# Linear-attention transformer layer with normalizations and a ReLU feed-forward block

A Trainium2 kernel in raw Bass, and a series of changes to it. Each change is traced through the code, then its result is given.

The kernel processes eight batches of 1024 rows as sixteen groups of 512 rows, in a software pipeline of steps -2 to 17 in which step n handles the feed-forward of group n, the attention output of group n+1, the load and transpose of group n+2 and the final norms of groups n-1 and n-2. For each batch the tensor engine forms a Gram matrix of `X[slot]`, and the tensor, vector, gpsimd and scalar engines turn it into one projection matrix `P_sb` that replaces the per-row attention. The sync queue refills the two `X` slots and stores the two `res` halves, while constants and weights come in over the sync, scalar and gpsimd queues. All ordering between engines and queues is by counting semaphores, with the expected counts in the pipeline computed from the step or batch number. Steps 2 to 9 run in a loop of two trips of four steps, and the other steps are unrolled.

## The inputs

The reference program's inputs, by name, type and shape:

~~~text
L0_attn_x: float32 [8, 1024, 128]
L0_attn_Wq: float32 [128, 128]
L0_attn_bq: float32 [128]
L0_attn_Wk1: float32 [128, 128]
L0_attn_bk1: float32 [128]
L0_attn_Wk2: float32 [128, 128]
L0_attn_bk2: float32 [128]
L0_attn_Wv1: float32 [128, 128]
L0_attn_bv1: float32 [128]
L0_attn_Wv2: float32 [128, 128]
L0_attn_bv2: float32 [128]
L0_attn_g1: float32 [16]
L0_attn_g2: float32 [16]
L0_attn_g3: float32 [16]
L0_attn_g4: float32 [16]
L0_attn_ln_g: float32 [128]
L0_attn_ln_b: float32 [128]
L0_attn_Wo: float32 [128, 128]
L0_attn_bo: float32 [128]
L0_ffn_router_w: float32 [8, 128]
L0_ffn_router_b: float32 [8]
L0_ffn_w1: float32 [8, 128, 512]
L0_ffn_b1: float32 [8, 512]
L0_ffn_w2: float32 [8, 512, 128]
L0_ffn_b2: float32 [8, 128]
L0_ffn_gamma: float32 [128]
L0_ffn_beta: float32 [128]
~~~

## The kernel

This version passes the check below.

~~~python
from contextlib import ExitStack
import concourse.bass as bass
from concourse import mybir
BATCHES, SEQ, C, HEADS, FF = 8, 1024, 128, 16, 512
HEAD = C // HEADS
EPS = 1e-5
TILE = 128
SEQ_TILES = SEQ // TILE
TILES = 4
GROUP = TILES * TILE
SEQ_GROUPS = SEQ // GROUP
GROUPS = BATCHES * SEQ_GROUPS
FCH = FF // 128
XW = C + 2
PERIOD = 4
def build(nc, x, Wq, bq, Wk1, bk1, Wk2, bk2, Wv1, bv1, Wv2, bv2, g1, g2, g3, g4, ln_g, ln_b, Wo, bo,
          w1, b1, w2, b2, gamma, beta, out):
    f32 = mybir.dt.float32
    f32r = mybir.dt.float32r
    ALU = mybir.AluOpType
    ACT = mybir.ActivationFunctionType
    x_v = x.rearrange("b (p t) c -> b p t c", t=SEQ_TILES)
    out_v = out.rearrange("b (p t) c -> b p t c", t=SEQ_TILES)
    ctx = ExitStack()
    with ctx:
        def sb(name, shape, dt=f32):
            return ctx.enter_context(nc.sbuf_tensor(name, shape, dt))
        def bank(name):
            return ctx.enter_context(nc.psum_tensor(name, [128, 512], f32))
        def sem(name):
            return ctx.enter_context(nc.semaphore(name))
        ident = sb("ident", [128, 128])
        ones = sb("ones", [128, 128])
        center = sb("center", [128, 128])
        inv_c = sb("inv_c", [128, 1])
        head_mask = sb("head_mask", [128, 128])
        w_raw = sb("w_raw", [128, 6, 128])
        AqT = sb("AqT", [128, XW])
        A_kv = sb("A_kv", [128, 5, 128])
        WoT = sb("WoT", [128, 128])
        Wog = sb("Wog", [128, 128])
        bv_rows = sb("bv_rows", [128, 3, 128])
        nbv_rows = sb("nbv_rows", [128, 2, 128])
        cols = sb("cols", [128, 4])
        gcols = sb("gcols", [128, 4])
        gmask = sb("gmask", [128, 4, 128])
        lnb_wide = sb("lnb_wide", [128, 128])
        bo_rows = sb("bo_rows", [128, 128])
        u_rows = sb("u_rows", [128, 128])
        w1_sb = sb("w1_sb", [128, FF])
        w1_hi = sb("w1_hi", [128, FF], f32r)
        w1_lo = sb("w1_lo", [128, FF], f32r)
        b1_sb = sb("b1_sb", [128, FCH])
        w2_sb = sb("w2_sb", [128, FCH, C])
        b2_rows = sb("b2_rows", [128, C])
        gamma_rows = sb("gamma_rows", [128, C])
        beta_rows = sb("beta_rows", [128, C])
        eps_col = sb("eps_col", [128, 1])
        warm = sb("warm", [128, 1])
        X = [sb(f"X{i}", [128, SEQ_TILES, XW]) for i in range(2)]
        G_sb = sb("G_sb", [128, XW])
        E_sb = sb("E_sb", [128, 2, 128])
        V_sb = sb("V_sb", [128, 2, 128])
        S_sb = sb("S_sb", [128, 2, 128])
        gv = sb("gv", [128, 2, 128])
        T_sb = sb("T_sb", [128, 2, 128])
        S12 = sb("S12", [128, 128])
        S12g = sb("S12g", [128, 2, 128])
        M_half = sb("M_half", [128, 128])
        M_sb = sb("M_sb", [128, 128])
        PT_sb = sb("PT_sb", [128, XW])
        P_sb = sb("P_sb", [128, XW])
        xT = sb("xT", [128, GROUP])
        zT = sb("zT", [128, GROUP])
        zT_sq = sb("zT_sq", [128, GROUP])
        xu = [sb(f"xu{i}", [128, TILES, C]) for i in range(2)]
        std1 = sb("std1", [128, TILES])
        rstd1 = sb("rstd1", [128, TILES])
        y1 = sb("y1", [128, TILES, C])
        st2 = sb("st2", [128, TILES // 2, 6])
        std2 = sb("std2", [128, TILES])
        rstd2 = sb("rstd2", [128, TILES])
        x1 = sb("x1", [128, TILES, C])
        x1T_hi = sb("x1T_hi", [128, GROUP], f32r)
        x1T_lo = sb("x1T_lo", [128, GROUP], f32r)
        x1b2 = [sb(f"x1b2{i}", [128, TILES, C]) for i in range(2)]
        x1beta = [sb(f"x1beta{i}", [128, TILES, C]) for i in range(2)]
        hT = sb("hT", [128, FCH, GROUP])
        y2 = sb("y2", [128, TILES, C])
        st3 = sb("st3", [128, TILES // 2, 6])
        std3 = sb("std3", [128, TILES])
        rstd3 = sb("rstd3", [128, TILES])
        y2n = sb("y2n", [128, TILES, C])
        y2g = sb("y2g", [128, TILES, C])
        y3 = sb("y3", [128, TILES, C])
        st4 = sb("st4", [128, TILES // 2, 6])
        std4 = sb("std4", [128, TILES])
        rstd4 = sb("rstd4", [128, TILES])
        res = [sb(f"res{i}", [128, TILES, C]) for i in range(2)]
        turn_ps = bank("turn_ps")
        z_ps = bank("z_ps")
        y_ps = bank("y_ps")
        up_ps = [bank("up_ps0"), bank("up_ps1"), bank("up_ps2")]
        down_ps = bank("down_ps")
        prep_ps = bank("prep_ps")
        var_ps = z_ps[:, 0:TILES]
        kv_ps = turn_ps[:, :].rearrange("p (j c) -> p j c", c=128)
        kv_loaded = sem("kv_loaded")
        bv_loaded = sem("bv_loaded")
        bk_loaded = sem("bk_loaded")
        ln_loaded = sem("ln_loaded")
        qo_loaded = sem("qo_loaded")
        attn_rows = sem("attn_rows")
        ffn_rows = sem("ffn_rows")
        x_loaded = [sem("x_loaded0"), sem("x_loaded1")]
        res_free = [sem("res_free0"), sem("res_free1")]
        const_set = sem("const_set")
        consts = sem("consts")
        kv_turned = sem("kv_turned")
        o_turned = sem("o_turned")
        lnb_ready = sem("lnb_ready")
        WoT_ready = sem("WoT_ready")
        A_ready = sem("A_ready")
        nbv_ready = sem("nbv_ready")
        u_done = sem("u_done")
        masks_ready = sem("masks_ready")
        u_ready = sem("u_ready")
        gram_done = sem("gram_done")
        ev_done = sem("ev_done")
        s_done = sem("s_done")
        pt_done = sem("pt_done")
        p_done = sem("p_done")
        xT_done = sem("xT_done")
        z_done = sem("z_done")
        var_done = sem("var_done")
        y_done = sem("y_done")
        x1T_done = sem("x1T_done")
        up_done = sem("up_done")
        down_done = sem("down_done")
        G_out = sem("G_out")
        PT_out = sem("PT_out")
        P_out = sem("P_out")
        xT_out = sem("xT_out")
        z_out = sem("z_out")
        std1_out = sem("std1_out")
        std2_out = sem("std2_out")
        std3_out = sem("std3_out")
        std4_out = sem("std4_out")
        x1hi_out = sem("x1hi_out")
        relu_out = sem("relu_out")
        EV_out = sem("EV_out")
        S_out = sem("S_out")
        w1_split = sem("w1_split")
        x1lo_out = sem("x1lo_out")
        r1_out = sem("r1_out")
        y1_out = sem("y1_out")
        st2_out = sem("st2_out")
        r2_out = sem("r2_out")
        x1_out = sem("x1_out")
        y2_out = sem("y2_out")
        st3_out = sem("st3_out")
        r3_out = sem("r3_out")
        y2n_out = sem("y2n_out")
        st4_out = sem("st4_out")
        r4_out = sem("r4_out")
        res_out = sem("res_out")
        xu_out = sem("xu_out")
        sq_out = sem("sq_out")
        m_step = sem("m_step")
        M_out = sem("M_out")
        x1b2_out = sem("x1b2_out")
        x1beta_out = sem("x1beta_out")
        y2g_out = sem("y2g_out")
        y3_out = sem("y3_out")
        def wait(eng, s, value):
            if isinstance(value, int) and value <= 0:
                return
            eng.wait_ge(s, value)
        def two(stats, k):
            return stats[:, :, k:6:3]
        def pairs(t, i):
            return t[:, 2 * i:2 * i + 2, :].rearrange("p t c -> p c t")
        def column(v):
            return v.rearrange("(p o) -> p o", o=1)
        def spread(v):
            return v.rearrange("(o c) -> o c", o=1).to_broadcast([128, C])
        def rows(t, n=TILES):
            return t.unsqueeze(1).to_broadcast([128, n, 128])
        def prepare(eng, b1_):
            wait(eng, S_out, b1_)
            wait(eng, pt_done, b1_ - 1)
            k = (b1_ - 1) * 4
            eng.tensor_tensor(gv[:, :, :], V_sb[:, :, :], gmask[:, 0:2, :], ALU.mult).then_inc(m_step, 1)
            eng.tensor_tensor(S12[:, :], S_sb[:, 0, :], S_sb[:, 1, :], ALU.mult).then_inc(m_step, 1)
            wait(eng, m_step, k + 2)
            eng.tensor_tensor(T_sb[:, :, :], S_sb[:, :, :], gv[:, :, :], ALU.mult).then_inc(m_step, 1)
            eng.tensor_tensor(S12g[:, :, :], rows(S12[:, :], 2), gmask[:, 2:4, :], ALU.mult).then_inc(m_step, 1)
            wait(eng, m_step, k + 4)
            eng.tensor_tensor(M_half[:, :], T_sb[:, 0, :], T_sb[:, 1, :], ALU.add).then_inc(M_out, 1)
            wait(eng, M_out, b1_ * 2 - 1)
            eng.tensor_tensor(M_sb[:, :], M_half[:, :], S12g[:, 0, :], ALU.add).then_inc(M_out, 1)
        class Step:
            def __init__(self, c, i=None):
                self.c, self.i = c, i
                self.s = c % PERIOD
                self.n = c if i is None else i * PERIOD + c
                def has(k):
                    return i is not None or 0 <= c + k < GROUPS
                self.cur, self.prev, self.prev2 = has(0), has(-1), has(-2)
                self.nxt, self.nxt2 = has(1), has(2)
                self.prep = c % 2 == 0 and has(2)
                self.gram = c % 2 == 1 and has(3)
            def seq(self, k):
                q = (self.c + k) // SEQ_GROUPS
                return q if self.i is None else self.i * (PERIOD // SEQ_GROUPS) + q
            def slot(self, k):
                return ((self.s + k) // SEQ_GROUPS) % 2
            def loads(self, k):
                q = (self.c + k) // PERIOD + 1
                return 16 * q if self.i is None else (self.i + q) * 16
        def run_steps(eng, body):
            first, loops = 2, (GROUPS - 5) // PERIOD
            for c in range(-2, first):
                body(Step(c))
            with eng.Fori(0, loops) as i:
                for c in range(first, first + PERIOD):
                    body(Step(c, i))
            for c in range(first + loops * PERIOD, GROUPS + 2):
                body(Step(c))
        ATTN_ROWS = 16 * (4 + 1)
        FFN_ROWS = 16 * 6
        block = ctx.enter_context(nc.Block())
        @block.sync
        def _(sp):
            def load_x(b, slot):
                sp.dma_start(X[slot][:, :, 0:C], x_v[b, :, :, :]).then_inc(x_loaded[slot], 16)
            for g in range(SEQ_GROUPS):
                sp.sem_inc(res_free[g], 16)
            load_x(0, 0)
            for i, w in enumerate((Wv1, Wv2, Wk1, Wk2)):
                sp.dma_start(w_raw[:, i, :], w[:, :]).then_inc(kv_loaded, 16)
            for i, v in enumerate((bv1, bv2, bv1)):
                sp.dma_start(bv_rows[:, i, :], spread(v)).then_inc(bv_loaded, 16)
            for dst, v in ((cols[:, 0:1], bk1), (cols[:, 1:2], bk2)):
                sp.dma_start(dst, column(v)).then_inc(bk_loaded, 16)
            for i, w in enumerate((Wo, Wq)):
                sp.dma_start(w_raw[:, 4 + i, :], w[:, :]).then_inc(qo_loaded, 16)
            load_x(1, 1)
            def pair(b, last):
                for k in range(2):
                    if not last:
                        wait(sp, xu_out, (b + k) * 2 + 2)
                        wait(sp, xT_done, (b + k) * 2 + 2)
                        sp.dma_start(X[k][:, :, 0:C],
                                     x_v[b + (k + 2), :, :, :] if isinstance(b, int) else
                                     x_v[bass.ds(b + (k + 2), 1), :, :, :].rearrange("o p t c -> (o p) t c")
                                     ).then_inc(x_loaded[k], 16)
                    for g in range(SEQ_GROUPS):
                        n = (b + k) * 2 + g
                        wait(sp, res_out, n + 1)
                        o = (out_v[b + k, :, :, :] if isinstance(b, int) else
                             out_v[bass.ds(b + k, 1), :, :, :].rearrange("o p t c -> (o p) t c"))
                        sp.dma_start(o[:, g * TILES:(g + 1) * TILES, :], res[g][:, :, :]).then_inc(res_free[g], 16)
            with sp.Fori(0, BATCHES // 2 - 1) as i:
                pair(i * 2, False)
            pair(BATCHES - 2, True)
            for g in range(SEQ_GROUPS):
                sp.wait_ge(res_free[g], 16 * (BATCHES + 1))
        @block.gpsimd
        def _(pool):
            pool.memset(ident[:, :], 0.0).then_inc(const_set, 1)
            pool.memset(head_mask[:, :], 1.0).then_inc(const_set, 1)
            pool.wait_ge(const_set, 1)
            pool.affine_select(out=ident[:, :], in_=ident[:, :], compare_op=ALU.not_equal, fill=1.0, base=0,
                               pattern=[[-1, 128]], channel_multiplier=1).then_inc(consts, 1)
            for i in range(2):
                pool.memset(X[i][:, :, C:C + 1], 1.0)
                pool.memset(X[i][:, :, C + 1:XW], 0.0)
            pool.memset(ones[:, :], 1.0)
            pool.memset(center[:, :], -1.0 / C)
            pool.memset(inv_c[:, :], 1.0 / C)
            pool.memset(eps_col[:, :], EPS)
            pool.memset(AqT[:, C + 1:XW], 0.0).then_inc(consts, 1)
            pool.wait_ge(const_set, 2)
            blocks = head_mask[:, :].rearrange("p (h j) -> p h j", j=HEAD)
            pool.affine_select(out=blocks, in_=blocks, compare_op=ALU.is_ge, fill=0.0, base=0,
                               pattern=[[-HEAD, HEADS], [0, HEAD]], channel_multiplier=1).then_inc(const_set, 1)
            pool.wait_ge(const_set, 3)
            pool.affine_select(out=blocks, in_=blocks, compare_op=ALU.is_ge, fill=0.0, base=HEAD - 1,
                               pattern=[[HEAD, HEADS], [0, HEAD]], channel_multiplier=-1).then_inc(consts, 1)
            for i, g in enumerate((g1, g3, g4, g2)):
                pool.dma_start(gcols[:, i:i + 1],
                               g.rearrange("(h o) -> h o", o=1).to_broadcast([HEADS, HEAD])).then_inc(attn_rows, 16)
            pool.dma_start(AqT[:, C:C + 1], column(bq)).then_inc(attn_rows, 16)
            for dst, v in ((b2_rows, b2[0, :]), (beta_rows, beta), (gamma_rows, gamma)):
                pool.dma_start(dst[:, :], spread(v)).then_inc(ffn_rows, 16)
            pool.dma_start(w1_sb[:, :], w1[0, :, :]).then_inc(ffn_rows, 16)
            with nc.allow_non_contiguous_dma(reason="b1 by columns, once"):
                pool.dma_start(b1_sb[:, :], b1[0, :].rearrange("(k p) -> p k", p=128)).then_inc(ffn_rows, 16)
            pool.dma_start(w2_sb[:, :, :], w2[0, :, :].rearrange("(k p) c -> p k c", p=128)).then_inc(ffn_rows, 16)
            pool.wait_ge(masks_ready, 1)
            def body(st):
                n, s = st.n, st.s
                if st.prep and st.c != -2:
                    prepare(pool, st.seq(2) + 1)
                if st.prev and st.c != GROUPS:
                    wait(pool, y2n_out, n)
                    pool.tensor_tensor(y2g[:, :, :], y2n[:, :, :], rows(gamma_rows[:, :]), ALU.mult).then_inc(y2g_out, 1)
                    wait(pool, y2g_out, n)
                    wait(pool, x1beta_out, n)
                    wait(pool, res_out, n - 1)
                    pool.tensor_tensor(y3[:, :, :], y2g[:, :, :], x1beta[(s - 1) % 2][:, :, :], ALU.add).then_inc(y3_out, 1)
                if st.nxt2:
                    m = n + 2
                    slot, g = st.slot(2), s % 2
                    wait(pool, x_loaded[slot], st.loads(2))
                    if st.c == -2:
                        pool.wait_ge(u_ready, 1)
                    wait(pool, y1_out, m - 1)
                    pool.tensor_tensor(xu[s % 2][:, :, :], X[slot][:, g * TILES:(g + 1) * TILES, 0:C],
                                       rows(u_rows[:, :]), ALU.add).then_inc(xu_out, 1)
                if st.nxt:
                    m = n + 1
                    wait(pool, x1_out, m + 1)
                    if st.c == -1:
                        pool.wait_ge(ffn_rows, FFN_ROWS)
                    wait(pool, y2_out, m - 1)
                    pool.tensor_tensor(x1b2[(s + 1) % 2][:, :, :], x1[:, :, :], rows(b2_rows[:, :]), ALU.add).then_inc(x1b2_out, 1)
                    wait(pool, y3_out, m - 1)
                    pool.tensor_tensor(x1beta[(s + 1) % 2][:, :, :], x1[:, :, :], rows(beta_rows[:, :]), ALU.add).then_inc(x1beta_out, 1)
            run_steps(pool, body)
        @block.scalar
        def _(act):
            for dst, v in ((cols[:, 2:3], column(ln_g)), (cols[:, 3:4], column(ln_b)), (bo_rows[:, :], spread(bo))):
                act.dma_start(dst, v).then_inc(ln_loaded, 16)
            act.wait_ge(consts, 2)
            act.activation(warm[:, :], eps_col[:, :], ACT.Sqrt)
            def output_weights():
                act.wait_ge(consts, 2)
                act.wait_ge(ln_loaded, 16 * 3)
                act.activation(lnb_wide[:, :], ones[:, :], ACT.Copy, scale=cols[:, 3:4]).then_inc(lnb_ready, 1)
                act.wait_ge(o_turned, 1)
                act.activation(WoT[:, :], down_ps[:, 0:128], ACT.Copy).then_inc(WoT_ready, 1)
                act.activation(Wog[:, :], down_ps[:, 0:128], ACT.Copy, scale=cols[:, 2:3]).then_inc(WoT_ready, 1)
            def std(src, dst, done, scale):
                act.activation(dst[:, :], src, ACT.Sqrt, bias=eps_col[:, :], scale=scale).then_inc(done, 1)
            def relu(st, k):
                n = st.n
                wait(act, up_done, n * FCH + (k + 1))
                act.activation(hT[:, k, :], up_ps[k % 3][:, :], ACT.Relu, bias=b1_sb[:, k:k + 1]).then_inc(relu_out, 1)
            def body(st):
                n, s = st.n, st.s
                if st.c == -2:
                    act.wait_ge(gram_done, 1)
                    act.activation(G_sb[:, :], prep_ps[:, 0:XW], ACT.Copy).then_inc(G_out, 1)
                    output_weights()
                if st.nxt:
                    m = n + 1
                    wait(act, z_done, m + 1)
                    wait(act, var_done, m)
                    act.activation(zT_sq[:, :], z_ps[:, :], ACT.Square, bias=P_sb[:, C:C + 1]).then_inc(sq_out, 1)
                    wait(act, y_done, m)
                    act.activation(zT[:, :], z_ps[:, :], ACT.Identity, bias=P_sb[:, C:C + 1]).then_inc(z_out, 1)
                if st.cur:
                    if st.c == 0:
                        act.wait_ge(ffn_rows, FFN_ROWS)
                    relu(st, 0)
                if st.prev:
                    wait(act, st3_out, n)
                    std(two(st3, 2), std3, std3_out, 1.0 / C)
                if st.cur:
                    relu(st, 1)
                    relu(st, 2)
                    relu(st, 3)
                if st.nxt:
                    wait(act, var_done, n + 2)
                    wait(act, r1_out, n + 1)
                    std(var_ps, std1, std1_out, 1.0)
                if st.nxt2:
                    m = n + 2
                    wait(act, xT_done, m + 1)
                    wait(act, z_done, m)
                    act.activation(xT[:, :], turn_ps[:, :], ACT.Copy).then_inc(xT_out, 1)
                if st.prep:
                    b = st.seq(2)
                    wait(act, pt_done, b + 1)
                    wait(act, p_done, b)
                    act.activation(PT_sb[:, :], prep_ps[:, 0:XW], ACT.Copy).then_inc(PT_out, 1)
                if st.nxt:
                    wait(act, st2_out, n + 2)
                    wait(act, r2_out, n + 1)
                    std(two(st2, 2), std2, std2_out, 1.0 / C)
                if st.prep:
                    b = st.seq(2)
                    wait(act, p_done, b + 1)
                    wait(act, z_done, b * 2)
                    act.activation(P_sb[:, 0:C + 1], prep_ps[:, 0:C + 1], ACT.Copy).then_inc(P_out, 1)
                if st.gram:
                    b = st.seq(3)
                    wait(act, gram_done, b + 1)
                    wait(act, ev_done, b)
                    wait(act, EV_out, b)
                    act.activation(G_sb[:, :], prep_ps[:, 0:XW], ACT.Copy).then_inc(G_out, 1)
                if st.nxt:
                    m = n + 1
                    wait(act, x1T_done, m + 1)
                    wait(act, up_done, m * FCH)
                    wait(act, x1lo_out, m)
                    act.activation(x1T_hi[:, :], turn_ps[:, :], ACT.Copy).then_inc(x1hi_out, 1)
                if st.prev:
                    wait(act, st4_out, n)
                    std(two(st4, 2), std4, std4_out, 1.0 / C)
            run_steps(act, body)
        @block.vector
        def _(dve):
            dve.wait_ge(consts, 1)
            dve.wait_ge(kv_turned, 1)
            dve.tensor_tensor(A_kv[:, 0:2, :], kv_ps[:, 0:2, :], rows(ident[:, :], 2), ALU.add)
            dve.tensor_tensor(A_kv[:, 2, :], kv_ps[:, 0, :], ident[:, :], ALU.add)
            dve.tensor_tensor(A_kv[:, 3:5, :], kv_ps[:, 2:4, :], rows(ident[:, :], 2), ALU.add).then_inc(A_ready, 1)
            dve.wait_ge(consts, 3)
            dve.tensor_tensor(center[:, :], center[:, :], ident[:, :], ALU.add)
            dve.wait_ge(bv_loaded, 16 * 3)
            dve.tensor_scalar(nbv_rows[:, :, :], bv_rows[:, 1:3, :], float(SEQ), None, ALU.mult).then_inc(nbv_ready, 1)
            def factors():
                dve.wait_ge(attn_rows, ATTN_ROWS)
                for i in range(4):
                    dve.tensor_scalar(gmask[:, i, :], head_mask[:, :], gcols[:, i:i + 1], 1.0 / (SEQ * SEQ), ALU.mult, ALU.mult)
                dve.wait_ge(qo_loaded, 16 * 2)
                dve.tensor_tensor(AqT[:, 0:C], w_raw[:, 5, :], ident[:, :], ALU.add).then_inc(masks_ready, 1)
            def u_row():
                dve.wait_ge(u_done, 1)
                dve.wait_ge(ln_loaded, 16 * 3)
                dve.tensor_tensor(u_rows[:, :], y_ps[:, 0:C], bo_rows[:, :], ALU.add).then_inc(u_ready, 1)
            def stats(t, st, done):
                for i in range(TILES // 2):
                    last = dve.bn_stats(st[:, i, :], pairs(t, i))
                last.then_inc(done, 1)
            def normalize(dst, src, st, rstd, done):
                for t in range(TILES):
                    last = dve.tensor_scalar(dst[:, t, :], src[:, t, :], st[:, t // 2, 3 * (t % 2) + 1:3 * (t % 2) + 2],
                                             rstd[:, t:t + 1], ALU.subtract, ALU.mult)
                last.then_inc(done, 1)
            def body(st):
                n, s = st.n, st.s
                if st.prep:
                    b = st.seq(2)
                    if st.c == -2:
                        dve.wait_ge(nbv_ready, 1)
                    wait(dve, ev_done, b + 1)
                    wait(dve, s_done, b)
                    wait(dve, M_out, b * 2)
                    dve.scalar_tensor_tensor(out=E_sb[:, :, :].rearrange("p j c -> p (j c)"),
                                             in0=bv_rows[:, 0:2, :].rearrange("p j c -> p (j c)"),
                                             scalar=G_sb[:, C:C + 1], in1=prep_ps[:, 0:256],
                                             op0=ALU.mult, op1=ALU.add)
                    dve.tensor_tensor(V_sb[:, :, :].rearrange("p j c -> p (j c)"), prep_ps[:, 256:512],
                                      nbv_rows[:, :, :].rearrange("p j c -> p (j c)"), ALU.add).then_inc(EV_out, 1)
                if st.prev:
                    wait(dve, down_done, n)
                    wait(dve, x1b2_out, n)
                    dve.tensor_tensor(y2[:, :, :], down_ps[:, :].rearrange("p (t c) -> p t c", c=C),
                                      x1b2[(s - 1) % 2][:, :, :], ALU.add).then_inc(y2_out, 1)
                    wait(dve, y2_out, n)
                    stats(y2, st3, st3_out)
                if st.prep:
                    b = st.seq(2)
                    if st.c == -2:
                        dve.wait_ge(bk_loaded, 16 * 2)
                    wait(dve, EV_out, b + 1)
                    wait(dve, s_done, b + 1)
                    for j in range(2):
                        last = dve.scalar_tensor_tensor(out=S_sb[:, j, :], in0=V_sb[:, 1 - j, :],
                                                        scalar=cols[:, j:j + 1],
                                                        in1=prep_ps[:, j * 128:(j + 1) * 128],
                                                        op0=ALU.mult, op1=ALU.add)
                    last.then_inc(S_out, 1)
                if st.c == -2:
                    factors()
                    u_row()
                if st.c == -1:
                    dve.wait_ge(ffn_rows, FFN_ROWS)
                    dve.tensor_copy(w1_hi[:, :], w1_sb[:, :]).then_inc(w1_split, 1)
                    dve.wait_ge(w1_split, 1)
                    dve.tensor_tensor(w1_lo[:, :], w1_sb[:, :], w1_hi[:, :].bitcast(f32), ALU.subtract).then_inc(w1_split, 1)
                if st.prev:
                    wait(dve, std3_out, n)
                    dve.reciprocal(rstd3[:, :], std3[:, :]).then_inc(r3_out, 1)
                    wait(dve, r3_out, n)
                    normalize(y2n, y2, st3, rstd3, y2n_out)
                if st.prev2:
                    wait(dve, std4_out, n - 1)
                    dve.reciprocal(rstd4[:, :], std4[:, :]).then_inc(r4_out, 1)
                    wait(dve, r4_out, n - 1)
                    wait(dve, res_free[s % 2], st.seq(-2) * 16 + 16)
                    normalize(res[s % 2], y3, st4, rstd4, res_out)
                if st.c == -2:
                    dve.wait_ge(masks_ready, 1)
                    prepare(dve, 1)
                if st.nxt:
                    m = n + 1
                    wait(dve, std1_out, m + 1)
                    dve.reciprocal(rstd1[:, :], std1[:, :]).then_inc(r1_out, 1)
                    wait(dve, r1_out, m + 1)
                    wait(dve, y_done, m + 1)
                    wait(dve, xu_out, m + 1)
                    for t in range(TILES):
                        last = dve.scalar_tensor_tensor(out=y1[:, t, :], in0=y_ps[:, t * C:(t + 1) * C],
                                                        scalar=rstd1[:, t:t + 1], in1=xu[(s + 1) % 2][:, t, :],
                                                        op0=ALU.mult, op1=ALU.add)
                    last.then_inc(y1_out, 1)
                    wait(dve, y1_out, m + 1)
                    stats(y1, st2, st2_out)
                if st.nxt:
                    m = n + 1
                    wait(dve, std2_out, m + 1)
                    dve.reciprocal(rstd2[:, :], std2[:, :]).then_inc(r2_out, 1)
                    wait(dve, r2_out, m + 1)
                    wait(dve, x1T_done, m)
                    wait(dve, x1beta_out, m)
                    normalize(x1, y1, st2, rstd2, x1_out)
                if st.c == GROUPS:
                    wait(dve, y2n_out, n)
                    dve.tensor_tensor(y2g[:, :, :], y2n[:, :, :], rows(gamma_rows[:, :]), ALU.mult).then_inc(y2g_out, 1)
                    wait(dve, y2g_out, n)
                    dve.tensor_tensor(y3[:, :, :], y2g[:, :, :], x1beta[(s - 1) % 2][:, :, :], ALU.add).then_inc(y3_out, 1)
                if st.prev:
                    wait(dve, y3_out, n)
                    stats(y3, st4, st4_out)
                if st.nxt:
                    m = n + 1
                    wait(dve, x1hi_out, m + 1)
                    wait(dve, up_done, m * FCH)
                    dve.tensor_tensor(x1T_lo[:, :], turn_ps[:, :], x1T_hi[:, :].bitcast(f32), ALU.subtract).then_inc(x1lo_out, 1)
            run_steps(dve, body)
        @block.tensor
        def _(pe):
            def mm(o, lhsT, rhs, start=True, stop=True, **kw):
                return pe.matmul(o, lhsT, rhs, start=start, stop=stop, **kw)
            def turn_kv():
                pe.wait_ge(consts, 1)
                pe.wait_ge(kv_loaded, 16 * 4)
                for i in range(4):
                    last = pe.transpose(kv_ps[:, i, :], w_raw[:, i, :], ident[:, :])
                last.then_inc(kv_turned, 1)
            def turn_o():
                pe.wait_ge(qo_loaded, 16 * 2)
                pe.transpose(down_ps[:, 0:128], w_raw[:, 4, :], ident[:, :]).then_inc(o_turned, 1)
                pe.wait_ge(lnb_ready, 1)
                pe.wait_ge(WoT_ready, 2)
                mm(y_ps[:, 0:C], lnb_wide[:, :], WoT[:, :]).then_inc(u_done, 1)
            def gram(b1_, m, slot):
                wait(pe, x_loaded[slot], m)
                wait(pe, P_out, b1_ - 1)
                for t in range(SEQ_TILES):
                    last = mm(prep_ps[:, 0:XW], X[slot][:, t, 0:C], X[slot][:, t, :],
                              start=(t == 0), stop=(t == SEQ_TILES - 1))
                last.then_inc(gram_done, 1)
            def up(n, k):
                if isinstance(n, int) and n == 0:
                    pe.wait_ge(w1_split, 2)
                wait(pe, x1hi_out, n + 1)
                if k >= 3:
                    wait(pe, relu_out, n * FCH + (k - 2))
                part = slice(k * 128, (k + 1) * 128)
                mm(up_ps[k % 3][:, :], w1_hi[:, part], x1T_hi[:, :], start=True, stop=False)
                mm(up_ps[k % 3][:, :], w1_lo[:, part], x1T_hi[:, :], start=False, stop=False)
                wait(pe, x1lo_out, n + 1)
                mm(up_ps[k % 3][:, :], w1_hi[:, part], x1T_lo[:, :], start=False, stop=True).then_inc(up_done, 1)
            def attention_matrix(b):
                wait(pe, M_out, (b + 1) * 2)
                mm(prep_ps[:, 0:XW], M_sb[:, :], AqT[:, :], start=True, stop=False)
                mm(prep_ps[:, C:C + 1], S12g[:, 1, :], ones[:, 0:1], start=False, stop=True).then_inc(pt_done, 1)
            def body(st):
                n, s = st.n, st.s
                if st.c == -2:
                    turn_kv()
                    pe.wait_ge(consts, 2)
                    gram(1, 16, 0)
                    pe.wait_ge(A_ready, 1)
                if st.prep:
                    b = st.seq(2)
                    wait(pe, G_out, b + 1)
                    mm(prep_ps[:, 0:256], G_sb[:, 0:C], A_kv[:, 0:2, :].rearrange("p j c -> p (j c)"))
                    mm(prep_ps[:, 256:512], G_sb[:, C:C + 1].to_broadcast([128, 128]),
                       A_kv[:, 1:3, :].rearrange("p j c -> p (j c)")).then_inc(ev_done, 1)
                if st.c == -2:
                    turn_o()
                if st.nxt:
                    m = n + 1
                    wait(pe, xT_out, m + 1)
                    wait(pe, P_out, st.seq(1) + 1)
                    wait(pe, std1_out, m)
                    mm(z_ps[:, :], P_sb[:, 0:C], xT[:, :]).then_inc(z_done, 1)
                if st.cur:
                    up(n, 0)
                    up(n, 1)
                if st.prep:
                    b = st.seq(2)
                    wait(pe, EV_out, b + 1)
                    for j in range(2):
                        last = mm(prep_ps[:, j * 128:(j + 1) * 128], A_kv[:, 3 + j, :], E_sb[:, j, :])
                    last.then_inc(s_done, 1)
                if st.cur:
                    up(n, 2)
                    up(n, 3)
                if st.nxt:
                    m = n + 1
                    wait(pe, z_out, m + 1)
                    wait(pe, sq_out, m + 1)
                    for t in range(TILES):
                        last = mm(z_ps[:, t:t + 1], zT_sq[:, t * TILE:(t + 1) * TILE], inv_c[:, :])
                    last.then_inc(var_done, 1)
                    wait(pe, y1_out, m)
                    for t in range(TILES):
                        last = mm(y_ps[:, t * C:(t + 1) * C], zT[:, t * TILE:(t + 1) * TILE], Wog[:, :])
                    last.then_inc(y_done, 1)
                if st.c == -2:
                    pe.wait_ge(masks_ready, 1)
                if st.c == -1:
                    pe.wait_ge(u_ready, 1)
                if st.nxt2:
                    m = n + 2
                    slot, g = st.slot(2), s % 2
                    wait(pe, x_loaded[slot], st.loads(2))
                    wait(pe, x1lo_out, n + 1)
                    for t in range(TILES):
                        last = pe.transpose(turn_ps[:, t * TILE:(t + 1) * TILE], X[slot][:, g * TILES + t, 0:C], ident[:, :])
                    last.then_inc(xT_done, 1)
                if st.cur:
                    wait(pe, relu_out, n * FCH + FCH)
                    wait(pe, y2_out, n)
                    for t in range(TILES):
                        if t == 2 and st.prep:
                            attention_matrix(st.seq(2))
                        for k in range(FCH):
                            last = mm(down_ps[:, t * C:(t + 1) * C], hT[:, k, t * TILE:(t + 1) * TILE], w2_sb[:, k, :],
                                      start=(k == 0), stop=(k == FCH - 1))
                    last.then_inc(down_done, 1)
                elif st.prep:
                    attention_matrix(st.seq(2))
                if st.prep:
                    b = st.seq(2)
                    wait(pe, PT_out, b + 1)
                    mm(prep_ps[:, 0:C], PT_sb[:, 0:C], center[:, :])
                    mm(prep_ps[:, C:C + 1], center[:, :], PT_sb[:, C:C + 1]).then_inc(p_done, 1)
                if st.gram:
                    gram(st.seq(3) + 1, st.loads(3), st.slot(3))
                if st.nxt:
                    m = n + 1
                    wait(pe, x1_out, m + 1)
                    wait(pe, xT_out, min(n + 3, GROUPS) if isinstance(n, int) else n + 3)
                    for t in range(TILES):
                        last = pe.transpose(turn_ps[:, t * TILE:(t + 1) * TILE], x1[:, t, :], ident[:, :])
                    last.then_inc(x1T_done, 1)
            run_steps(pe, body)
_ATTN = ['x', 'Wq', 'bq', 'Wk1', 'bk1', 'Wk2', 'bk2', 'Wv1', 'bv1', 'Wv2', 'bv2', 'g1', 'g2', 'g3', 'g4',
         'ln_g', 'ln_b', 'Wo', 'bo']
_FFN = ['w1', 'b1', 'w2', 'b2', 'gamma', 'beta']
_INS = ['L0_attn_' + n for n in _ATTN] + ['L0_ffn_' + n for n in _FFN]
def kernel(**inputs):
    import numpy as _np
    import concourse.bacc as _bacc
    from concourse import mybir as _mybir
    from concourse.bass_utils import run_bass_kernel_spmd as _run
    nc = _bacc.Bacc("TRN2", target_bir_lowering=False, num_devices=1)
    arrays, args = {}, []
    for name in _INS:
        a = _np.ascontiguousarray(inputs[name])
        arrays[f"in_{name}"] = a
        args.append(nc.dram_tensor(f"in_{name}", a.shape, _mybir.dt.from_np(a.dtype), kind="ExternalInput").ap())
    out = nc.dram_tensor("out_0", (BATCHES, SEQ, C), _mybir.dt.float32, kind="ExternalOutput").ap()
    build(nc, *args, out)
    r = _run(nc, [arrays], core_ids=[0])
    return r.results[0]["out_0"]
~~~

## The check

Each version is built for the chip and then run in the instruction-level simulator with its race detector on. The run must end, and the outputs must be finite and agree with the reference within bounds. A version can fail by a data race (a PSUM bank conflict among them), a semaphore race, a deadlock, NaN or inf, wrong values, a read of memory that it has not written, or a refusal by the build. The simulator fills memory that was never written with NaN and refuses most reads of bytes that still belong to an earlier tile.

## Change 1, to the kernel above

~~~diff
--- before.py
+++ after.py
@@ -246,24 +246,28 @@
             for i, w in enumerate((Wo, Wq)):
                 sp.dma_start(w_raw[:, 4 + i, :], w[:, :]).then_inc(qo_loaded, 16)
             load_x(1, 1)
-            def pair(b, last):
+            def store(b):
+                for g in range(SEQ_GROUPS):
+                    wait(sp, res_out, b * SEQ_GROUPS + (g + 1))
+                    o = (out_v[b, :, :, :] if isinstance(b, int) else
+                         out_v[bass.ds(b, 1), :, :, :].rearrange("o p t c -> (o p) t c"))
+                    sp.dma_start(o[:, g * TILES:(g + 1) * TILES, :], res[g][:, :, :]).then_inc(res_free[g], 16)
+            def reload(b, slot):
+                wait(sp, xu_out, b * SEQ_GROUPS + SEQ_GROUPS)
+                wait(sp, xT_done, b * SEQ_GROUPS + SEQ_GROUPS)
+                sp.dma_start(X[slot][:, :, 0:C],
+                             x_v[b + 2, :, :, :] if isinstance(b, int) else
+                             x_v[bass.ds(b + 2, 1), :, :, :].rearrange("o p t c -> (o p) t c")
+                             ).then_inc(x_loaded[slot], 16)
+            reload(0, 0)
+            reload(1, 1)
+            store(0)
+            with sp.Fori(0, (BATCHES - 4) // 2) as i:
                 for k in range(2):
-                    if not last:
-                        wait(sp, xu_out, (b + k) * 2 + 2)
-                        wait(sp, xT_done, (b + k) * 2 + 2)
-                        sp.dma_start(X[k][:, :, 0:C],
-                                     x_v[b + (k + 2), :, :, :] if isinstance(b, int) else
-                                     x_v[bass.ds(b + (k + 2), 1), :, :, :].rearrange("o p t c -> (o p) t c")
-                                     ).then_inc(x_loaded[k], 16)
-                    for g in range(SEQ_GROUPS):
-                        n = (b + k) * 2 + g
-                        wait(sp, res_out, n + 1)
-                        o = (out_v[b + k, :, :, :] if isinstance(b, int) else
-                             out_v[bass.ds(b + k, 1), :, :, :].rearrange("o p t c -> (o p) t c"))
-                        sp.dma_start(o[:, g * TILES:(g + 1) * TILES, :], res[g][:, :, :]).then_inc(res_free[g], 16)
-            with sp.Fori(0, BATCHES // 2 - 1) as i:
-                pair(i * 2, False)
-            pair(BATCHES - 2, True)
+                    reload(i * 2 + (k + 2), k)
+                    store(i * 2 + (k + 1))
+            for b in range(BATCHES - 3, BATCHES):
+                store(b)
             for g in range(SEQ_GROUPS):
                 sp.wait_ge(res_free[g], 16 * (BATCHES + 1))
         @block.gpsimd
~~~

The change replaces the sync queue's `pair` helper with separate `store` and `reload` functions and issues the refills of `X` ahead of earlier output stores. Two things are to be checked: whether every `reload` wait on `xu_out` and `xT_done` can be met before any store queued behind it is needed to raise `res_free`, and whether every reader of `X[slot]`, `gram` included, has finished when `reload` overwrites it.

The sync queue runs `reload(0, 0)`, `reload(1, 1)`, `store(0)`, then `reload(b + 1)` ahead of `store(b)` up to b = 4, then stores 5 to 7. `reload(b + 1)` waits for 2b+4 on `xu_out` and `xT_done`, which step 2b+1 gives. Ahead of it, `store(b - 1)` waits for `res_out` at 2b, also from step 2b+1. That step's `normalize` into `res` needs `res_free` at 16b, raised by `store(b - 2)`, earlier still. `store(b)` is first needed in step 2b+4, and the refilled batch b+3 is first read by `gram` in step 2b+3. Every wait points backwards, so no circle forms.

The readers of batch b are gpsimd's two `xu` additions, counted by `xu_out` at 2b+2, and on the tensor engine `gram` and the transposes of groups 2b and 2b+1. `gram` is issued before those transposes. The Trainium skill's page "TensorE: Matmul & The Clock Gate" states that matmuls, which include transposes, complete in program order, so `xT_done` at 2b+2 covers `gram` too. The refill touches idle bytes only.

Verdict: it passes the check.

Result: the version passed the check.

## Change 2, on top of change 1

~~~diff
--- before.py
+++ after.py
@@ -295,7 +295,9 @@
             for i, g in enumerate((g1, g3, g4, g2)):
                 pool.dma_start(gcols[:, i:i + 1],
                                g.rearrange("(h o) -> h o", o=1).to_broadcast([HEADS, HEAD])).then_inc(attn_rows, 16)
-            pool.dma_start(AqT[:, C:C + 1], column(bq)).then_inc(attn_rows, 16)
+            for dst, v in ((cols[:, 0:1], bk1), (cols[:, 1:2], bk2), (AqT[:, C:C + 1], bq), (cols[:, 2:3], ln_g), (cols[:, 3:4], ln_b)):
+                pool.dma_start(dst, column(v)).then_inc(attn_rows, 16)
+            pool.dma_start(bo_rows[:, :], spread(bo)).then_inc(attn_rows, 16)
             for dst, v in ((b2_rows, b2[0, :]), (beta_rows, beta), (gamma_rows, gamma)):
                 pool.dma_start(dst[:, :], spread(v)).then_inc(ffn_rows, 16)
             pool.dma_start(w1_sb[:, :], w1[0, :, :]).then_inc(ffn_rows, 16)
@@ -312,7 +314,6 @@
                     pool.tensor_tensor(y2g[:, :, :], y2n[:, :, :], rows(gamma_rows[:, :]), ALU.mult).then_inc(y2g_out, 1)
                     wait(pool, y2g_out, n)
                     wait(pool, x1beta_out, n)
-                    wait(pool, res_out, n - 1)
                     pool.tensor_tensor(y3[:, :, :], y2g[:, :, :], x1beta[(s - 1) % 2][:, :, :], ALU.add).then_inc(y3_out, 1)
                 if st.nxt2:
                     m = n + 2
~~~

The change adds gpsimd-queue loads of `bk1`, `bk2`, `ln_g`, `ln_b` and `bo`, counted on `attn_rows`, and removes the gpsimd wait on `res_out` before `y3`. Two things are to be checked: whether every load into `cols`, `bo_rows`, `gcols` and `AqT` is ordered before its readers by the semaphores they wait on, and whether `y3` is overwritten only after `normalize` into `res` has read it.

Gpsimd now issues ten loads on `attn_rows`: four into `gcols`, then `bk1`, `bk2`, `bq`, `ln_g`, `ln_b` and `bo`. Its fifth writes `cols[:, 0:1]`, which the sync queue's ninth load also writes, counted on `bk_loaded`. The sync queue reaches that load without a wait; gpsimd's waits ahead of its own are on `const_set`. The Trainium skill's page "DMA: Bandwidth & Descriptors" gives the completion semaphore as the only order between DMAs, so the two writes of `cols` race. Both carry `bk1`, so this overlap alone would leave correct bytes on a chip.

The ten loads sum to 160 while `ATTN_ROWS` stays 80, so that wait no longer proves that `bq`, the seventh, is in `AqT`.

For `y3`, step n's vector code raises `y2n_out` to n before `normalize(res[s % 2], y3, st4, rstd4, res_out)` reads group n-2. Gpsimd can then overwrite `y3` under that read, first in step 2. The `cols` writes go out during setup, so they are met first.

Verdict: it fails with a data race.

Result: the version failed with a data race.

~~~text
RaceCondition: Single-core race (core 0)
WRITE(cols) without proper synchronization with prior op WRITE(cols) that updates attn_rows to 80, but this WRITE only waited on attn_rows >= 0. Both are SDMA packets (numbered per (queue, engine) ring, over the whole run, in the order their producers registered them): prior is packets on SWDGE queue 0 (qPoolDynamic) engines 0,1,2,3,4,5,6,7,8,9,10,11,12,13,14,15 (#4 on engine 0); current is packets on HWDGE queue of SP (qSPDynamicHW) engines 0,1,2,3,4,5,6,7,8,9,10,11,12,13,14,15 (#8 on engine 0): different DMA queues, and nothing but a waited semaphore orders packets across queues. Remedy: wai [cut]
[cut]
~~~

## Change 3, to the kernel above

~~~diff
--- before.py
+++ after.py
@@ -241,8 +241,6 @@
                 sp.dma_start(w_raw[:, i, :], w[:, :]).then_inc(kv_loaded, 16)
             for i, v in enumerate((bv1, bv2, bv1)):
                 sp.dma_start(bv_rows[:, i, :], spread(v)).then_inc(bv_loaded, 16)
-            for dst, v in ((cols[:, 0:1], bk1), (cols[:, 1:2], bk2)):
-                sp.dma_start(dst, column(v)).then_inc(bk_loaded, 16)
             for i, w in enumerate((Wo, Wq)):
                 sp.dma_start(w_raw[:, 4 + i, :], w[:, :]).then_inc(qo_loaded, 16)
             load_x(1, 1)
@@ -291,7 +289,9 @@
             for i, g in enumerate((g1, g3, g4, g2)):
                 pool.dma_start(gcols[:, i:i + 1],
                                g.rearrange("(h o) -> h o", o=1).to_broadcast([HEADS, HEAD])).then_inc(attn_rows, 16)
-            pool.dma_start(AqT[:, C:C + 1], column(bq)).then_inc(attn_rows, 16)
+            for dst, v in ((cols[:, 0:1], bk1), (cols[:, 1:2], bk2), (AqT[:, C:C + 1], bq), (cols[:, 2:3], ln_g), (cols[:, 3:4], ln_b)):
+                pool.dma_start(dst, column(v)).then_inc(attn_rows, 16)
+            pool.dma_start(bo_rows[:, :], spread(bo)).then_inc(attn_rows, 16)
             for dst, v in ((b2_rows, b2[0, :]), (beta_rows, beta), (gamma_rows, gamma)):
                 pool.dma_start(dst[:, :], spread(v)).then_inc(ffn_rows, 16)
             pool.dma_start(w1_sb[:, :], w1[0, :, :]).then_inc(ffn_rows, 16)
~~~

The change removes the sync queue's `bk1` and `bk2` loads and adds gpsimd-queue loads of those, `ln_g`, `ln_b` and `bo`, all counted on `attn_rows`. Two things are to be checked: whether the vector engine's `bk_loaded` wait for 32 has increments that satisfy it, and whether `attn_rows` at `ATTN_ROWS` proves that the loads its waiter relies on have landed.

The removed sync loop held both increments of `bk_loaded`, which now stays at 0. The vector engine's `dve.wait_ge(bk_loaded, 16 * 2)` in step -2 can never pass, which would hang a chip as well.

`ATTN_ROWS` is 16 * (4 + 1) = 80, and gpsimd now issues ten loads on `attn_rows`, 160 in all. A count of 80 does not tell which have landed; `bq`, seventh in the list, may still be on its way to `AqT`.

A third place is met before either wait. The scalar queue opens with its loads of `ln_g`, `ln_b` and `bo`, the first into `cols[:, 2:3]`, counted on `ln_loaded`. Gpsimd's eighth load writes `cols[:, 2:3]` too, and the waits ahead of it are `const_set` at 1, 2 and 3. Two DMAs on two queues thus write one column with no semaphore waited on between them, which is a data race. Both carry `ln_g`, so that overlap alone leaves correct bytes. Both go out during setup, while the vector engine reaches `bk_loaded` only after `kv_turned`, `bv_loaded` and `ev_done`.

Verdict: it fails with a data race.

Result: the version failed with a data race.

~~~text
RaceCondition: Single-core race (core 0)
WRITE(cols) without proper synchronization with prior op WRITE(cols) that updates ln_loaded to 16, but this WRITE only waited on ln_loaded >= 0. Both are SDMA packets (numbered per (queue, engine) ring, over the whole run, in the order their producers registered them): prior is packets on HWDGE queue of Activation (qActDynamicHW) engines 0,1,2,3,4,5,6,7,8,9,10,11,12,13,14,15 (#0 on engine 0); current is packets on SWDGE queue 0 (qPoolDynamic) engines 0,1,2,3,4,5,6,7,8,9,10,11,12,13,14,15 (#7 on engine 0): different DMA queues, and nothing but a waited semaphore orders packets across queues. Re [cut]
[cut]
~~~

## Change 4, to the kernel above

~~~diff
--- before.py
+++ after.py
@@ -308,7 +308,6 @@
                     pool.tensor_tensor(y2g[:, :, :], y2n[:, :, :], rows(gamma_rows[:, :]), ALU.mult).then_inc(y2g_out, 1)
                     wait(pool, y2g_out, n)
                     wait(pool, x1beta_out, n)
-                    wait(pool, res_out, n - 1)
                     pool.tensor_tensor(y3[:, :, :], y2g[:, :, :], x1beta[(s - 1) % 2][:, :, :], ALU.add).then_inc(y3_out, 1)
                 if st.nxt2:
                     m = n + 2
@@ -495,7 +494,6 @@
                     wait(dve, res_free[s % 2], st.seq(-2) * 16 + 16)
                     normalize(res[s % 2], y3, st4, rstd4, res_out)
                 if st.c == -2:
-                    dve.wait_ge(masks_ready, 1)
                     prepare(dve, 1)
                 if st.nxt:
                     m = n + 1
~~~

The change removes the gpsimd wait on `res_out` before the `y3` addition and the vector wait on `masks_ready` before `prepare(dve, 1)`. Two things are to be checked: whether the writes of `gmask` in `factors` have completed before `prepare` reads them on the vector engine, and whether the previous group's `normalize` into `res` has finished reading `y3` before gpsimd overwrites it.

In step -2 `factors` writes the four slices of `gmask` and then `AqT[:, 0:C]`, whose addition carries `masks_ready`. `prepare(dve, 1)` multiplies `V_sb` by `gmask[:, 0:2, :]` after waiting for `S_out` at 1; its `pt_done` wait for 0 returns at once. `S_out` is raised by the second `S_sb` write, issued before `factors`. `u_row` in between waits on `u_done` and `ln_loaded`, which come from the tensor engine and the scalar queue. The waits therefore cover vector instructions up to `S_sb`, and the first `gmask` write follows it: the read races with it. The Trainium skill's page "VectorE: DVE Perf Modes" reports that one intervening vector instruction removes such a stale read, and the `AqT` and `u_rows` additions intervene, so here, by that measurement, only the simulator's rule is broken.

A second fault is real. In step n `y2n_out` reaches n before `normalize(res[s % 2], y3, st4, rstd4, res_out)` reads group n-2, so gpsimd can overwrite `y3` during that read. This starts in step 2, after the `gmask` read.

Verdict: it fails with a data race.

Result: the version failed with a data race.

~~~text
RaceCondition: Single-core race (core 0)
READ(gmask) without proper synchronization with prior op WRITE(gmask) which is DVE instruction #10, but this READ is only synchronized with DVE instructions through #9.
Prior Instruction I-953 : DVE TensorScalarPtr wait:S[attn_rows]>=80 out=[dt.float32@gmask_set:[[512, 128], [1, 128]]] in=[dt.float32@head_mask_set:[[128, 128], [1, 128]], dt.float32@gcols_set:[[4, 128], [1, 1]], 0.00000095367431640625] op0=AluOpType.mult reverse0=False op1=AluOpType.mult reverse1=False apply_transpose=False is_tensor_scalar_addr=False is_scalar_tensor_tensor=False is_tensor_tensor_scan=False negate_second_output=False 
[cut]
~~~

## Change 5, on top of change 1

~~~diff
--- before.py
+++ after.py
@@ -492,14 +492,17 @@
                     dve.reciprocal(rstd3[:, :], std3[:, :]).then_inc(r3_out, 1)
                     wait(dve, r3_out, n)
                     normalize(y2n, y2, st3, rstd3, y2n_out)
-                if st.prev2:
-                    wait(dve, std4_out, n - 1)
-                    dve.reciprocal(rstd4[:, :], std4[:, :]).then_inc(r4_out, 1)
-                    wait(dve, r4_out, n - 1)
-                    wait(dve, res_free[s % 2], st.seq(-2) * 16 + 16)
-                    normalize(res[s % 2], y3, st4, rstd4, res_out)
+                if st.prep:
+                    b = st.seq(2)
+                    wait(dve, EV_out, b + 1)
+                    wait(dve, s_done, b + 1)
+                    for j in range(2):
+                        last = dve.scalar_tensor_tensor(out=S_sb[:, j, :], in0=V_sb[:, 1 - j, :],
+                                                        scalar=cols[:, j:j + 1],
+                                                        in1=prep_ps[:, j * 128:(j + 1) * 128],
+                                                        op0=ALU.mult, op1=ALU.add)
+                    last.then_inc(S_out, 1)
                 if st.c == -2:
-                    dve.wait_ge(masks_ready, 1)
                     prepare(dve, 1)
                 if st.nxt:
                     m = n + 1
@@ -536,6 +539,12 @@
                     wait(dve, x1hi_out, m + 1)
                     wait(dve, up_done, m * FCH)
                     dve.tensor_tensor(x1T_lo[:, :], turn_ps[:, :], x1T_hi[:, :].bitcast(f32), ALU.subtract).then_inc(x1lo_out, 1)
+                if st.prev:
+                    wait(dve, std4_out, n)
+                    dve.reciprocal(rstd4[:, :], std4[:, :]).then_inc(r4_out, 1)
+                    wait(dve, r4_out, n)
+                    wait(dve, res_free[(s - 1) % 2], st.seq(-1) * 16 + 16)
+                    normalize(res[(s - 1) % 2], y3, st4, rstd4, res_out)
             run_steps(dve, body)
         @block.tensor
         def _(pe):
~~~

The change moves the `res` normalization to the end of the preceding step, puts an `S_sb` block with its `S_out` increment in its old place, and removes the vector wait on `masks_ready`. Two things are to be checked: whether `S_out` reaches each value `prepare` waits for only once that batch's `S_sb` is final, and whether `gmask` is complete when `prepare(dve, 1)` reads it.

The version it starts from already has an `if st.prep:` block that writes `S_sb` and raises `S_out`; the diff leaves it in place and adds another. In step -2, with b = 0, the vector queue holds the first two `S_sb` writes, `factors`, `u_row`, and then two more `S_sb` writes. The second pair waits for `EV_out` at 1, raised by the `V_sb` write ahead of the first pair, and for `s_done` at 1, raised by the tensor engine. Both were already met by the first pair, so neither covers it, and the rewrite of `S_sb[:, 0, :]` races with the first write. Its inputs are unchanged, so at this step a chip would store equal values.

The doubled count is a real fault in step 0: `S_out` already stands at 2, so gpsimd's `prepare` for batch 1 may read `S_sb` before that batch's values exist.

`prepare(dve, 1)` reads `gmask` behind `S_out` at 1, raised ahead of `factors`, so that read is uncovered too. It is issued after the second `S_sb` pair, so the rewrite is met first.

Verdict: it fails with a data race.

Result: the version failed with a data race.

~~~text
RaceCondition: Single-core race (core 0)
WRITE(S_sb) without proper synchronization with prior op WRITE(S_sb) which is DVE instruction #8, but this WRITE is only synchronized with DVE instructions through #7.
Prior Instruction I-984 : DVE TensorScalarPtr wait:S[s_done]>=1 out=[dt.float32@S_sb_set:[[256, 128], [1, 128]]] in=[dt.float32@V_sb_set+128:[[256, 128], [1, 128]], dt.float32@cols_set:[[4, 128], [1, 1]], dt.float32@prep_ps_set:[[512, 128], [1, 128]]] op0=AluOpType.mult reverse0=False op1=AluOpType.add reverse1=False apply_transpose=False is_tensor_scalar_addr=False is_scalar_tensor_tensor=True is_tensor_tensor_scan=False negate_second_output=False 
[cut]
~~~

## Change 6, to the kernel above

~~~diff
--- before.py
+++ after.py
@@ -308,7 +308,6 @@
                     pool.tensor_tensor(y2g[:, :, :], y2n[:, :, :], rows(gamma_rows[:, :]), ALU.mult).then_inc(y2g_out, 1)
                     wait(pool, y2g_out, n)
                     wait(pool, x1beta_out, n)
-                    wait(pool, res_out, n - 1)
                     pool.tensor_tensor(y3[:, :, :], y2g[:, :, :], x1beta[(s - 1) % 2][:, :, :], ALU.add).then_inc(y3_out, 1)
                 if st.nxt2:
                     m = n + 2
~~~

The change removes the gpsimd engine's wait on `res_out` for `n - 1` before it writes `y3`. Two things are to be checked: whether the remaining waits on `y2n_out`, `y2g_out` and `x1beta_out` imply that `normalize` into `res` has finished reading the previous group's `y3`, and whether they imply that `stats(y3, st4, st4_out)` for that group has finished reading it.

`y3` is one buffer. In step n, up to step 15, gpsimd writes group n-1 into it, and the vector engine reads group n-2 from it in `normalize(res[s % 2], y3, st4, rstd4, res_out)`. The vector queue first runs the `y2n` normalization, which raises `y2n_out` to n, then the `rstd4` reciprocal, then waits on `r4_out` and `res_free`, and only then makes its four reads of `y3`. `y2g_out` at n is gpsimd's own product behind `y2n_out`, and `x1beta_out` at n dates from gpsimd's step n-2. All three waits can pass with the four reads outstanding. In step 2 gpsimd can write group 1 over group 0 while the vector engine is still filling `res[0]`, a data race that could damage the output on a chip too.

The statistics are safe. `stats(y3, st4, st4_out)` for group n-2 raises `st4_out` to n-1; the scalar engine waits for that before it issues step n's `std3`, and `y2n` waits for `std3_out` at n. `y2n_out` at n therefore covers the statistics, but not the later `normalize`.

Verdict: it fails with a data race.

Result: the version failed with a data race.

~~~text
RaceCondition: Single-core race (core 0)
WRITE(y3) without proper synchronization with prior op READ(y3) which is DVE instruction #90, but this WRITE is only synchronized with DVE instructions through #88.
Prior Instruction I-1120 : DVE TensorScalarPtr wait:S[res_free0]>=R[DVE_tmp_1117] out=[dt.float32@res0_set:[[512, 128], [1, 128]]] in=[dt.float32@y3_set:[[512, 128], [1, 128]], dt.float32@st4_set+1:[[12, 128], [1, 1]], dt.float32@rstd4_set:[[4, 128], [1, 1]]] op0=AluOpType.subtract reverse0=False op1=AluOpType.mult reverse1=False apply_transpose=False is_tensor_scalar_addr=False is_scalar_tensor_tensor=False is_tensor_tensor_scan=False negate_second_output=False 
[cut]
~~~
